# A change to a kernel

A Trainium2 kernel in raw Bass. Each change is traced through the code before it is run; then its result is given, and at the end why.

## The inputs

From the reference program:

~~~python
kernel_name = 'mk_gnn_resnorm_d2_gnn_r32_2c7373'
~~~

The reference program's inputs, by name, type and shape:

~~~text
x: float32 [3125, 256]
src: int32 [50000]
dst: int32 [50000]
edge_attr_3: float32 [50000, 3]
edge_weight: float32 [50000]
L0_gnn_Wn: float32 [3, 256, 256]
L0_gnn_bn: float32 [3, 256]
L0_gnn_Ws: float32 [3, 256, 256]
L0_gnn_bs: float32 [3, 256]
L1_gnn_W: float32 [256, 256]
L1_gnn_a_src: float32 [8, 32]
L1_gnn_a_dst: float32 [8, 32]
L1_gnn_edge_W: float32 [256, 3]
L1_gnn_edge_b: float32 [256]
L1_gnn_bias: float32 [256]
~~~

## The kernel

This version passes the check below. Parts that the changes do not touch are left out, as marked.

~~~python
from contextlib import ExitStack
import numpy as np
import concourse.bass as bass
from concourse import mybir
F32 = mybir.dt.float32
BF16 = mybir.dt.bfloat16
I32 = mybir.dt.int32
ALU = mybir.AluOpType
ACT = mybir.ActivationFunctionType
X = mybir.AxisListType.X
P = 128
SHIFT = 7
N = 3125
D = 256
E = 50000
HOPS = 3
HEADS = 8
HD = D // HEADS
EF = 3
NW = 26
HI = 32
USED = (N + P - 1) // P
EP = 125
EC = E // EP
U = 8
NC = 416
assert EP * EC == E and EC % U == 0 and NC % 16 == 0 and NC % U == 0 and NW % 2 == 0
assert NC >= (E + USED * (P - 1)) // P and NW * P >= N
REC = 8
HX = D + HEADS
NB = NC // 16
LAG = 2
BIG = 1.0e38
EPS = 1e-5
def build(nc, x, src, dst, edge_attr, edge_weight, Wn, bn, Ws, bs, W, a_src, a_dst, edge_W, edge_b, bias, out,
          debug=()):
    dbg = dict(debug)
    with ExitStack() as ctx:
        def sb(name, shape, dt=F32, where=ctx):
            return where.enter_context(nc.sbuf_tensor(name, shape, dt))
        def sem(name):
            return ctx.enter_context(nc.semaphore(name))
        def dram(name, shape):
            return nc.dram_tensor(name, shape, F32, kind="Internal").ap()
        rows_dram = [dram("rows_by_src", [P * NC, REC]), dram("rows_by_dst", [P * NC, REC])]
        h_dram = [dram("h_even", [NW * P, D]), dram("h_odd", [NW * P, D])]
# ... lines 47 to 50 left out
        identf = sb("identf", [P, P])
# ... lines 52 to 61 left out
        wT = sb("wT", [P, 2 * HOPS + 1, 2, D])
        bias6 = sb("bias6", [6, HOPS, D], BF16)
        ew36 = sb("ew36", [36, D], BF16)
        onesb = sb("onesb", [6, P], BF16)
# ... lines 66 to 74 left out
        TERMS = 2 * EP + P + 1
# ... lines 76 to 86 left out
        BW = HOPS * D
# ... lines 88 to 112 left out
        acc = sb("acc", [P, NW, HX])
        hcur = sb("hcur", [P, NW, D])
        x0 = sb("x0", [P, NW, HX])
        stg = sb("stg", [P, 2, 2 * D])
        stgT = sb("stgT", [P, 2, 2 * D])
        elu = sb("elu", [P, 2, 2 * D])
# ... lines 119 to 143 left out
        bank = [ctx.enter_context(nc.psum_tensor(f"bank{i}", [P, 512], F32)) for i in range(8)]
# ... lines 145 to 158 left out
        s_d = sem("vector_step")
# ... lines 160 to 178 left out
        s_x = sem("x_loaded")
# ... lines 180 to 184 left out
        s_x0z = sem("x_tail_cleared")
        s_clr = sem("acc_cleared")
        s_g = [sem(f"rows_gathered{i}") for i in range(U)]
        s_oneh = sem("onehot_made")
        s_mm = sem("chunk_summed")
        s_add = sem("chunk_added")
        s_stg = sem("window_staged")
        s_stT = sem("window_transposed")
        s_stTs = sem("window_transpose_stored")
        s_lin = sem("window_multiplied")
        s_ea = sem("elu_parts")
        s_em = sem("elu_min")
        s_new = sem("window_done")
        s_hst = sem("h_stored")
        s_ln = sem("layer_norm_step")
        s_sq = sem("layer_norm_root")
        s_ss = sem("s_gathered")
        s_eaT = sem("features_transposed")
# ... lines 203 to 220 left out
        s_dbg = sem("dbg")
        def nodes(t, cols=None):
            return t.rearrange("(w p) d -> p w d", p=P)
        def windows(engine, row, c, n):
            return nc.values_load_multi_w_load_instructions(
                row[0:1, bass.ds(c, n)], engines=(engine,), min_val=0, max_val=NW - 1,
                skip_runtime_bounds_check_because="a count of the USED windows, less one")[1]
        groups = EC // U
        def split(eng, parts, full, sem_, q):
            for i in range(3):
                nc.vector.tensor_copy(parts[i], full).then_inc(sem_, 1)
                eng.wait_ge(sem_, q + 2 * i + 1)
                if i < 2:
                    nc.vector.tensor_tensor(full, full, parts[i], ALU.subtract).then_inc(sem_, 1)
                    eng.wait_ge(sem_, q + 2 * i + 2)
        def turn(k):
            return k if k < HOPS else k + 1
        FULLW = N // P
        zero_tile = ohlo[:, 0:NC * REC * 2 // P, :].bitcast(F32).rearrange("p a b -> p (a b)")
        LN_STEPS = 6
        AL_ENDS = 6
        AL_CARRY = 17
        dotT = dot[:, :, :].rearrange("p (b c) h -> p b (c h)", b=NB)
        sdeT = sde[:, :, :].rearrange("p (b c) h -> p b (c h)", b=NB)
        brk3 = brk.rearrange("p (b e) -> p b e", b=NB)
        block = ctx.enter_context(nc.Block())
        @block.sync
        def _(sp):
# ... lines 249 to 266 left out
            for a in range(3):
                sp.dma_start(bias6[2 * a:2 * a + 2, :, :], b_parts[:, a, :, :]).then_inc(s_small, 16)
            sp.wait_ge(s_split, 11)
            for a in range(3):
# ... lines 271 to 282 left out
                sp.dma_start(recs[k][:, 0:NC, :], rows_dram[k].rearrange("(p c) k -> p c k", p=P)).then_inc(s_back, 16)
            sp.wait_ge(s_x0z, 2)
            for t in (x0, hcur):
                sp.dma_start(t[:, 0:FULLW, 0:D], x[0:FULLW * P, :].rearrange("(w p) d -> p w d", p=P)).then_inc(s_x, 16)
                sp.dma_start(t[0:N - FULLW * P, FULLW, 0:D], x[FULLW * P:N, :]).then_inc(s_x, 16)
            for k in range(HOPS - 1):
                sp.wait_ge(s_new, NW * (k + 1))
                sp.dma_start(nodes(h_dram[k]), hcur[:, :, :]).then_inc(s_hst, 16)
            sp.wait_ge(s_new, NW * (HOPS + 1))
            sp.dma_start(nodes(hh_dram), x0[:, :, 0:D]).then_inc(s_hst, 16)
            sp.wait_ge(s_ln, LN_STEPS + 2)
            sp.dma_start(nodes(ss_dram), s_src[:, :, :]).then_inc(s_hst, 16)
            sp.wait_ge(s_al, AL_ENDS)
            sp.dma_start(edge_dram, ends[:, :, :].rearrange("p b k -> p (b k)")).then_inc(s_end, 16)
            sp.wait_ge(s_end, 16)
# ... lines 298 to 302 left out
            for c in range(16):
                sp.dma_start(cin[c * HEADS:(c + 1) * HEADS, :, :].rearrange("p b k -> p (b k)"),
                             carry_dram[:, c * NB * 2:(c + 1) * NB * 2]).then_inc(s_end, 16)
            sp.wait_ge(s_ln, 2 * LN_STEPS + 6)
            sp.dma_start(out[0:FULLW * P, :].rearrange("(w p) d -> p w d", p=P), hcur[:, 0:FULLW, :]).then_inc(s_out, 16)
            sp.dma_start(out[FULLW * P:N, :], hcur[0:N - FULLW * P, FULLW, :]).then_inc(s_out, 16)
            sp.wait_ge(s_out, 32)
        @block.gpsimd
        def _(pool):
            pool.memset(identf[:, :], 0.0).then_inc(s_lane, 1)
            pool.memset(ones[:, :], 1.0).then_inc(s_lane, 1)
            pool.iota(iota_i[:, :], [[1, NC]], base=0, channel_multiplier=0).then_inc(s_lane, 1)
            pool.iota(lane_i[:, :], [[1, 1]], base=0, channel_multiplier=1).then_inc(s_lane, 1)
            pool.wait_ge(s_lane, 4)
            pool.affine_select(out=identf[:, :], in_=identf[:, :], compare_op=ALU.not_equal, fill=1.0, base=0,
                               pattern=[[-1, P]], channel_multiplier=1).then_inc(s_lane, 1)
            pool.affine_select(out=tri[:, :], in_=ones[:, :], compare_op=ALU.is_gt, fill=0.0, base=0,
                               pattern=[[-1, P]], channel_multiplier=1).then_inc(s_lane, 1)
            pool.affine_select(out=triu[:, :], in_=ones[:, :], compare_op=ALU.is_gt, fill=0.0, base=0,
                               pattern=[[1, P]], channel_multiplier=-1).then_inc(s_lane, 1)
            pool.wait_ge(s_fill, 1 + 32)
            pool.wait_ge(s_rec, 6)
            for k in range(2):
                with pool.Fori(0, groups // 2) as t:
                    for h in range(2):
                        g = 2 * t + h
                        pool.wait_ge(s_leave, g + groups * k + 1)
                        pool.wait_ge(s_pos, g + groups * k + 1)
                        pool.nop(nofuse=True)
                        for j in range(U):
                            pool.indirect_dma_start(
# ... lines 334 to 336 left out
                                in_offset=None).then_inc(s_scat[h], 16)
            def gather(p, t, table, ring, first):
                for j in range(U):
                    if ring is not None and not first:
                        pool.wait_ge(s_mm, ring * NC + (t - 1) * U + j + 1)
                        pool.nop(nofuse=True)
                    if j % 4 == 0:
                        pool.wait_ge(s_idx, p * (2 * NC // U + 2) + 2 * t + j // 4 + 1)
                        pool.nop(nofuse=True)
                    o = gath[:, j, :] if ring is not None else gath[:, j, 0:HEADS]
                    pool.indirect_dma_start(
                        out=o, out_offset=None, in_=table,
                        in_offset=bass.IndirectOffsetOnAxis(ap=idx[:, j:j + 1], axis=0)).then_inc(s_g[j], 16)
            for k in range(HOPS):
                if k >= 1:
                    pool.wait_ge(s_hst, 16 * k)
                gather(k, 0, x if k == 0 else h_dram[k - 1], k, k == 0)
                with pool.Fori(1, NC // U) as t:
                    gather(k, t, x if k == 0 else h_dram[k - 1], k, False)
            pool.wait_ge(s_hst, 16 * (HOPS + 1))
            pool.nop(nofuse=True)
            with pool.Fori(0, NC // U) as t:
                gather(HOPS, t, ss_dram, None, False)
            gather(HOPS + 1, 0, hh_dram, HOPS, False)
            with pool.Fori(1, NC // U) as t:
                gather(HOPS + 1, t, hh_dram, HOPS, False)
        @block.tensor
        def _(pe):
# ... lines 365 to 374 left out
            for k in range(2):
                def count(t, start, stop):
                    pe.wait_ge(s_oh, k * (groups + 1) + t + 2)
                    for j in range(0, U, 4):
                        i = pe.matmul(bank[0][:, :], ohhi[0:EP, bass.ds(t * U + j, 4), :].rearrange("p c k -> p (c k)"),
                                      ohlo[0:EP, bass.ds(t * U + j, 4), :].rearrange("p c k -> p (c k)"),
                                      start=start and j == 0, stop=stop and j == U - 4, skip_group_check=True)
                    return i
                pe.wait_ge(s_wT, 2 * HOPS + 1)
                count(0, True, False)
                with pe.Fori(1, groups - 1) as t:
                    count(t, False, False)
                count(groups - 1, False, True).then_inc(s_hist, 1)
                pe.wait_ge(s_part, 4 * k + 4)
                pe.matmul(bank[1][0:HI, 0:P], fold[:, :], blocks[:, :], start=True, stop=True).then_inc(s_sum, 1)
# ... lines 390 to 398 left out
                def spread(t, s, n, cold):
# ... lines 400 to 416 left out
                    yield
                def rank_step(t, first, last=False):
                    for s in range(2):
                        n = 2 * (groups * k + t) + s
                        pe.wait_ge(s_hiTs, n + 1)
                        if not first:
                            pe.wait_ge(s_rank, n - 1)
                        ahead = iter(()) if last and s else spread(t + s, 1 - s, n + 1, first and s == 0)
                        for half in range(2):
                            pe.wait_ge(s_tab, (EC // 2 + 1) * k + U // 2 * t + 2 * s + half + 1)
                            for j in (2 * half, 2 * half + 1):
                                pe.matmul(bank[7 * s][0:EP, j * P:(j + 1) * P], ohhiT[:, 4 * s + j, :],
                                          table[:, half, :], start=True, stop=True,
                                          skip_group_check=True).then_inc(s_look, 1)
                            for j in (2 * half, 2 * half + 1):
                                c = t * U + 4 * s + j
                                i = pe.matmul(bank[2][0:HI, 0:P],
                                              ohhi[0:EP, bass.ds(c, 1), :].rearrange("p c k -> p (c k)"),
                                              ohlo[0:EP, bass.ds(c, 1), :].rearrange("p c k -> p (c k)"),
                                              start=False, stop=False, skip_group_check=True)
                            i.then_inc(s_upd, 1)
                            next(ahead, None)
                for _ in spread(0, 0, 2 * groups * k, k == 0):
                    pass
                rank_step(0, k == 0)
                with pe.Fori(1, groups - 1) as t:
                    rank_step(t, False)
                rank_step(groups - 1, False, True)
            pe.wait_ge(s_rank, 4 * groups)
            def sum_chunks(k, t, first):
                for j in range(U):
                    n = k * NC + t * U + j
                    pe.wait_ge(s_g[j], 16 * (turn(k) * (NC // U) + t + 1))
                    pe.wait_ge(s_oneh, n + 1)
                    if not (first and j < 4):
                        pe.wait_ge(s_add, n - 3)
                    pe.matmul(bank[j % 4][:, 0:D], onehot[:, j % 4, :], gath[:, j, :], start=True,
                              stop=True).then_inc(s_mm, 1)
            def dense(k, t, first):
                parts = 4 if k < HOPS else 2
                for s in range(2):
                    n = k * NW + 2 * t + s
                    pe.wait_ge(s_stg, n + 1)
                    if not first:
                        pe.wait_ge(s_stTs, n - 1)
                    for q in range(parts):
                        i = pe.transpose(bank[4 + s][:, q * P:(q + 1) * P], stg[:, s, q * P:(q + 1) * P], identf[:, :])
                    i.then_inc(s_stT, 1)
                for s in range(2):
                    n = k * NW + 2 * t + s
                    pe.wait_ge(s_stTs, n + 1)
                    if not first:
                        pe.wait_ge(s_new, n - 1)
                    for q in range(parts):
                        i = pe.matmul(bank[6 + s][:, 0:D], stgT[:, s, q * P:(q + 1) * P],
                                      wT[:, 2 * k + q // 2, q % 2, :], start=q == 0, stop=k == HOPS and q == parts - 1)
                    if k < HOPS:
                        i = pe.matmul(bank[6 + s][:, 0:D], onesb[:, :], bias6[:, k, :], start=False, stop=True)
                    i.then_inc(s_lin, 1)
            pe.wait_ge(s_small, 16 * (2 * HOPS + 5 + 12))
            for k in range(HOPS):
                sum_chunks(k, 0, k == 0)
                with pe.Fori(1, NC // U) as t:
                    sum_chunks(k, t, False)
                dense(k, 0, k == 0)
                with pe.Fori(1, NW // 2) as t:
                    dense(k, t, False)
            dense(HOPS, 0, False)
            with pe.Fori(1, NW // 2) as t:
                dense(HOPS, t, False)
            def transpose_features(g, s):
                pe.wait_ge(s_fst, g + 1)
                pe.wait_ge(s_fsl, g + 1)
                pe.nop(nofuse=True)
                for j in range(4):
                    i = pe.transpose(bank[s][0:36, 0:2 * P].bitcast(BF16)[:, j * P:(j + 1) * P], fst[:, 4 * s + j, 0:36],
                                     identb[:, :])
                i.then_inc(s_eaT, 1)
            def score(t, first):
                ws = windows(mybir.EngineType.PE, win_next, t * U, U) if not first else (
                    (None, *windows(mybir.EngineType.PE, win_next, 1, U - 1)))
                for j in range(U):
                    n = t * U + j
                    if not (first and j < 2):
                        pe.wait_ge(s_oneh, HOPS * NC + n - 1)
                    pe.transpose(bank[2 + j % 2][:, 0:P // 2].bitcast(BF16), fst[:, j, 36:37].broadcast_to([P, P]),
                                 identb[:, :]).then_inc(s_lrow, 1)
                    if j % 4 == 0:
                        pe.wait_ge(s_eaTs, 2 * t + j // 4 + 1)
                    if not (first and j < 2):
                        pe.wait_ge(s_relu, n - 1)
                    pe.matmul(bank[4 + j % 2][:, 0:D], eaT[:, j // 4, (j % 4) * P:(j % 4 + 1) * P], ew36[:, :],
                              start=True, stop=True).then_inc(s_enc, 1)
                    if not (first and j == 0):
                        look_up(n - 1, (j - 1) % U, ws[j], first and 1 <= j < 3)
                    if j % 4 == 1:
                        transpose_features(2 * t + j // 4 + 1, 1 - j // 4)
            def look_up(n, j, w, cold):
                pe.wait_ge(s_oneh, HOPS * NC + n + 1)
                if not cold:
                    pe.wait_ge(s_em, (HOPS - 1) * NW + n - 1)
                    pe.wait_ge(s_sde, n - 1)
                for i in range(3):
                    mm = pe.matmul(bank[6 + j % 2][:, 0:HX], onehotb[:, j % 4, :],
                                   h_parts[i][:, bass.ds(w, 1), :].rearrange("p c k -> p (c k)"),
                                   start=i == 0, stop=i == 2)
                mm.then_inc(s_hd_, 1)
# ... lines 524 to 540 left out
            def attend(t):
                for j in range(U):
                    n = HOPS * NC + t * U + j
                    pe.wait_ge(s_val, t * U + j + 1)
                    pe.wait_ge(s_vx, t * U + j + 1)
                    pe.wait_ge(s_oneh, NC + n + 1)
                    pe.wait_ge(s_add, n - 3)
                    pe.matmul(bank[4 + j % 4][:, 0:HX], onehot[:, j % 4, :], val[:, j % 4, :], start=True,
                              stop=True).then_inc(s_mm, 1)
# ... lines 550 to 552 left out
        def _(act):
            for m in range(2 * HOPS + 1):
                act.wait_ge(s_wT_pe, m + 1)
                nc.scalar.copy(wT[:, m, :, :].rearrange("p a o -> p (a o)"), bank[m % 2][:, :]).then_inc(s_wT, 1)
            for k in range(2):
                act.wait_ge(s_seed, k + 1)
                nc.scalar.copy(table[:, 0, :], bank[2][0:HI, 0:P]).then_inc(s_tab, 1)
                def stage(c, j):
                    nc.scalar.copy(kst[0:EP, j:j + 4], key_f[0:EP, bass.ds(c, 4)]).then_inc(s_kst, 1)
                stage(0, 0)
                stage(4, 4)
                def store_hiT(g, s):
                    act.wait_ge(s_hiT, g + 1)
                    nc.scalar.copy(ohhiT[:, 4 * s:4 * s + 4, :],
                                   bank[3 + s][0:HI, 0:4 * EP].rearrange("p (a e) -> p a e", a=4)).then_inc(s_hiTs, 1)
                def step(t, last=False):
                    for j in range(U):
                        if j % 4 == 2:
                            act.wait_ge(s_eq, 5 * (2 * (groups * k + t) + j // 4) + 4)
                            act.nop(nofuse=True)
                            stage((t + 1) * U + j - 2, j - 2)
                        if j % 2:
                            act.wait_ge(s_upd, EC // 2 * k + U // 2 * t + j // 2 + 1)
                            nc.scalar.copy(table[:, (j // 2 + 1) % 2, :], bank[2][0:HI, 0:P]).then_inc(s_tab, 1)
                        if j % 4 == 1 and not (last and j == 5):
                            store_hiT(2 * (groups * k + t) + j // 4 + 1, 1 - j // 4)
                store_hiT(2 * groups * k, 0)
                step(0)
                with act.Fori(1, groups - 1) as t:
                    step(t)
                step(groups - 1, True)
            def dense(k, t):
                parts = 4 if k < HOPS else 2
                for s in range(2):
                    n = k * NW + 2 * t + s
                    act.wait_ge(s_stT, n + 1)
                    nc.scalar.copy(stgT[:, s, 0:parts * P], bank[4 + s][:, 0:parts * P]).then_inc(s_stTs, 1)
                if k < HOPS - 1:
                    for s in range(2):
                        n = k * NW + 2 * t + s
                        act.wait_ge(s_em, n + 1)
                        nc.scalar.activation(elu[:, s, 0:D], bank[6 + s][:, 0:D], ACT.Relu).then_inc(s_ea, 1)
                        nc.scalar.activation(elu[:, s, D:2 * D], elu[:, s, D:2 * D], ACT.Exp).then_inc(s_ea, 1)
            def stage_idx(p, t, h, first=False):
                if not (first and p == 0):
                    for j in range(4 * h, 4 * h + 4):
                        act.wait_ge(s_g[j], 16 * (p * (NC // U) + t))
                    act.nop(nofuse=True)
                if p == HOPS and not first:
                    nc.scalar.copy(s_sb[:, bass.ds((t - 1) * U + 4 * h, 4), :],
                                   gath[:, 4 * h:4 * h + 4, 0:HEADS]).then_inc(s_ss, 1)
                r, col = (recs[0], 1) if p < HOPS else (recs[1], 0)
                nc.scalar.copy(idx[:, 4 * h:4 * h + 4],
                               r[:, bass.ds(t * U + 4 * h, 4), col].bitcast(I32)).then_inc(s_idx, 1)
            act.wait_ge(s_back, 32)
            act.wait_ge(s_lo7, 2)
            for k in range(HOPS + 1):
                if k < HOPS:
                    stage_idx(k, 0, 0, True)
                    stage_idx(k, 0, 1, True)
                    with act.Fori(0, NC // U) as t:
                        stage_idx(k, t + 1, 0)
                        stage_idx(k, t + 1, 1)
                with act.Fori(0, NW // 2) as t:
                    dense(k, t)
                if k == HOPS - 1:
                    act.wait_ge(s_ln, 4)
                    nc.scalar.activation(stat[:, :, 2], stat[:, :, 1], ACT.Sqrt).then_inc(s_sq, 1)
            act.wait_ge(s_lo7, 3)
            def stage_recs(c, j):
                e = recs[1][:, bass.ds(c, 4), 2:8].bitcast(BF16)
                nc.scalar.copy(fst[:, j:j + 4, 36], lo_s[:, bass.ds(c, 4)]).then_inc(s_fsl, 1)
                for a in range(3):
                    i = nc.scalar.copy(fst[:, j:j + 4, 12 * a:12 * a + 12].rearrange("p c (b f) -> p c b f", b=3),
                                       e[:, :, 4 * a:4 * a + 4].unsqueeze(2).broadcast_to([P, 4, 3, 4]))
                i.then_inc(s_fst, 1)
# ... lines 629 to 632 left out
            def keep_s_dst(n, j):
                act.wait_ge(s_hd_, n + 1)
                act.nop(nofuse=True)
                nc.scalar.copy(sde[:, bass.ds(n, 1), :].rearrange("p c h -> p (c h)"),
                               bank[6 + j % 2][:, D:HX]).then_inc(s_sde, 1)
            def store_features(g, s):
                act.wait_ge(s_eaT, g + 1)
                nc.scalar.copy(eaT[:, s, :], bank[s][0:36, 0:2 * P].bitcast(BF16)).then_inc(s_eaTs, 1)
            def score(t):
                for j in range(U):
                    n = t * U + j
                    act.wait_ge(s_enc, n + 1)
                    if not (isinstance(t, int) and j < 4):
                        act.wait_ge(s_em, (HOPS - 1) * NW + n - 3)
                    nc.scalar.activation(encr[:, j % 4, :], bank[4 + j % 2][:, 0:D], ACT.Relu).then_inc(s_relu, 1)
                    if not (isinstance(t, int) and j == 0):
                        keep_s_dst(n - 1, (j - 1) % U)
                    if j % 4 == 2:
                        store_features(2 * t + j // 4 + 1, 1 - j // 4)
                    if j % 4 == 3:
                        stage_recs((t + 1) * U + j - 3, j - 3)
                        stage_idx(HOPS, t + 1, j // 4)
# ... lines 655 to 670 left out
            def attend(t):
                for j in range(U):
                    n = t * U + j
                    act.wait_ge(s_mm, HOPS * NC + n - 3)
                    act.nop(nofuse=True)
                    nc.scalar.copy(val[:, j % 4, D:HX], s_sb[:, bass.ds(n, 1), :].rearrange("p c h -> p (c h)")
                                   ).then_inc(s_vx, 1)
                    if j % 4 == 3:
                        stage_idx(HOPS + 1, t + 1, j // 4)
# ... lines 680 to 687 left out
        def _(dve):
# ... lines 689 to 829 left out
            def sum_chunks(k, t):
                row = win_late[0 if k < HOPS else 1]
                if isinstance(t, int):
                    ws = [None] * LAG + list(windows(mybir.EngineType.DVE, row, LAG, U - LAG))
                else:
                    ws = windows(mybir.EngineType.DVE, row, t * U, U)
                for j in range(U):
                    n = k * NC + t * U + j
                    c = t * U + j
                    cold = isinstance(t, int) and k == 0
                    m = n if k < HOPS else n + NC
                    if not (cold and j < 4):
                        dve.wait_ge(s_mm, n - 3)
                    if k < HOPS:
                        v.tensor_scalar(onehot[:, j % 4, :], iota_f[:, 0:P], lo_s[:, bass.ds(c, 1)],
                                        recs[0][:, bass.ds(c, 1), 2], ALU.is_equal, ALU.mult).then_inc(s_oneh, 1)
                    else:
                        v.tensor_scalar(onehot[:, j % 4, :], iota_f[:, 0:P], lo_s[:, bass.ds(c, 1)], None,
                                        ALU.is_equal).then_inc(s_oneh, 1)
                        dve.wait_ge(s_g[j], 16 * (turn(k) * (NC // U) + t + 1))
                        v.tensor_tensor(val[:, j % 4, 0:D].rearrange("p (h d) -> p h d", h=HEADS),
                                        gath[:, j, :].rearrange("p (h d) -> p h d", h=HEADS),
                                        s_sb[:, bass.ds(c, 1), :].rearrange("p c h -> p (c h)").unsqueeze(2)
                                        .broadcast_to([P, HEADS, HD]), ALU.mult).then_inc(s_val, 1)
                    if not (isinstance(t, int) and j < LAG):
                        add(k, n - LAG, (j - LAG) % U, ws[j])
            def add(k, n, j, w):
                wide = D if k < HOPS else HX
                b = bank[j % 4] if k < HOPS else bank[4 + j % 4]
                dve.wait_ge(s_mm, n + 1)
                dve.wait_ge(s_add, n) if not (isinstance(n, int) and n == 0) else None
                a = acc[:, bass.ds(w, 1), 0:wide].rearrange("p c d -> p (c d)")
                v.tensor_tensor(a, a, b[:, 0:wide], ALU.add).then_inc(s_add, 1)
            def dense(k, t, first):
                parts = 2 if k < HOPS else 1
                for s in range(2):
                    w = 2 * t + s
                    n = k * NW + w
                    if not first:
                        dve.wait_ge(s_stT, n - 1)
                    if k < HOPS:
                        v.tensor_copy(stg[:, s, 0:D], acc[:, bass.ds(w, 1), 0:D].rearrange("p c d -> p (c d)")
                                      ).then_inc(s_d, 1)
                        v.tensor_copy(stg[:, s, D:2 * D], hcur[:, bass.ds(w, 1), :].rearrange("p c d -> p (c d)")
                                      ).then_inc(s_stg, 1)
                    else:
                        v.tensor_copy(stg[:, s, 0:D], hcur[:, bass.ds(w, 1), :].rearrange("p c d -> p (c d)")
                                      ).then_inc(s_stg, 1)
                for s in range(2):
                    w = 2 * t + s
                    n = k * NW + w
                    h = hcur[:, bass.ds(w, 1), :].rearrange("p c d -> p (c d)")
                    y = bank[6 + s][:, 0:D]
                    xw = x0[:, bass.ds(w, 1), 0:D].rearrange("p c d -> p (c d)")
                    dve.wait_ge(s_lin, n + 1)
                    if k < HOPS - 1:
                        if not first:
                            dve.wait_ge(s_new, n - 1)
                        v.tensor_scalar(elu[:, s, D:2 * D], y, 0.0, None, ALU.min).then_inc(s_em, 1)
                    elif k == HOPS - 1:
                        v.tensor_tensor(h, xw, y, ALU.add).then_inc(s_new, 1)
                    else:
                        v.tensor_copy(xw, y).then_inc(s_new, 1)
                if k < HOPS - 1:
                    for s in range(2):
                        w = 2 * t + s
                        n = k * NW + w
                        dve.wait_ge(s_ea, 2 * n + 2)
                        v.scalar_tensor_tensor(out=hcur[:, bass.ds(w, 1), :].rearrange("p c d -> p (c d)"),
                                               in0=elu[:, s, D:2 * D], scalar=-1.0, in1=elu[:, s, 0:D],
                                               op0=ALU.add, op1=ALU.add).then_inc(s_new, 1)
            def layer_norm(q, r):
                sq = acc[:, :, 0:D]
                mean, var, root, inv = (stat[:, :, i] for i in range(4))
                v.tensor_reduce(mean, hcur[:, :, :], X, ALU.add).then_inc(s_ln, 1)
                dve.wait_ge(s_ln, q + 1)
                v.tensor_scalar(mean, mean, 1.0 / D, None, ALU.mult).then_inc(s_ln, 1)
                dve.wait_ge(s_ln, q + 2)
                mb = mean.unsqueeze(2).broadcast_to([P, NW, D])
                v.tensor_tensor(hcur[:, :, :], hcur[:, :, :], mb, ALU.subtract).then_inc(s_d, 1)
                dve.wait_ge(s_d, r + 1)
                v.tensor_tensor(sq, hcur[:, :, :], hcur[:, :, :], ALU.mult).then_inc(s_d, 1)
                dve.wait_ge(s_d, r + 2)
                v.tensor_reduce(var, sq, X, ALU.add).then_inc(s_ln, 1)
                dve.wait_ge(s_ln, q + 3)
                v.tensor_scalar(var, var, 1.0 / D, EPS, ALU.mult, ALU.add).then_inc(s_ln, 1)
                dve.wait_ge(s_sq, 1 if q == 0 else 2)
                v.reciprocal(inv, root).then_inc(s_ln, 1)
                dve.wait_ge(s_ln, q + 5)
                v.tensor_tensor(hcur[:, :, :], hcur[:, :, :], inv.unsqueeze(2).broadcast_to([P, NW, D]),
                                ALU.mult).then_inc(s_ln, 1)
                dve.wait_ge(s_ln, q + 6)
            dve.wait_ge(s_x, 64)
            for k in range(HOPS):
                v.memset(acc[:, :, :], 0.0).then_inc(s_clr, 1)
                dve.wait_ge(s_clr, k + 1)
                sum_chunks(k, 0)
                with dve.Fori(1, NC // U) as t:
                    sum_chunks(k, t)
                ws = windows(mybir.EngineType.DVE, win_late[0], NC, LAG)
                for n in range(LAG):
                    add(k, k * NC + NC - LAG + n, U - LAG + n, ws[n])
                dve.wait_ge(s_add, NC * (k + 1))
                if k:
                    dve.wait_ge(s_hst, 16 * k)
                dense(k, 0, k == 0)
                with dve.Fori(1, NW // 2) as t:
                    dense(k, t, False)
            dve.wait_ge(s_new, HOPS * NW)
            R = 3 * 2 * groups + HOPS * NW
            layer_norm(0, R)
            R += 2
            dense(HOPS, 0, False)
            with dve.Fori(1, NW // 2) as t:
                dense(HOPS, t, False)
            dve.wait_ge(s_new, (HOPS + 1) * NW)
            h4 = x0[:, :, 0:D]
            pr = acc[:, :, 0:D]
            for i, (a, o) in enumerate(((asrc_b, s_src[:, :, :]), (adst_b, x0[:, :, D:HX]))):
                for w in range(2):
                    half = slice(w * NW // 2, (w + 1) * NW // 2)
                    v.tensor_tensor(pr[:, half, :], h4[:, half, :],
                                    a[:, :].unsqueeze(1).broadcast_to([P, NW // 2, D]), ALU.mult).then_inc(s_d, 1)
                    R += 1
                    dve.wait_ge(s_d, R)
                    for ww in range(w * NW // 2, (w + 1) * NW // 2):
                        ins = v.tensor_reduce(o[:, ww, :], pr[:, ww, :].rearrange("p (h d) -> p h d", h=HEADS),
                                              X, ALU.add)
                    ins.then_inc(s_ln, 1)
                    dve.wait_ge(s_ln, LN_STEPS + 2 * i + w + 1)
            los(1)
            full = dot[:, 0:NC // 2, :].rearrange("p c (a f) -> p (c a) f", f=4)
            v.tensor_copy(full, recs[1][:, 0:NC, 3:7]).then_inc(s_split, 1)
            dve.wait_ge(s_split, 12)
            rb = recs[1][:, 0:NC, 2:8].bitcast(BF16)
            split(dve, [rb[:, :, 4 * i:4 * i + 4] for i in range(3)], full, s_split, 12)
            v.tensor_copy(lo_s[:, NC:NC + U], lo_s[:, NC - U:NC]).then_inc(s_lo7, 1)
            dve.wait_ge(s_lo7, 3)
            dve.wait_ge(s_hst, 16 * (HOPS + 1))
            split(dve, [h_parts[i][:, :, :] for i in range(3)], x0[:, :, :], s_split, 17)
            def score(t):
                for j in range(U):
                    n = t * U + j
                    cold = isinstance(t, int)
                    dve.wait_ge(s_lrow, n + 1)
                    if not (cold and j < 4):
                        dve.wait_ge(s_hd_, n - 3)
                    v.tensor_scalar(onehotb[:, j % 4, :], bank[2 + j % 2][:, 0:P // 2].bitcast(BF16), lane_f[:, 0:1], None,
                                    ALU.is_equal).then_inc(s_oneh, 1)
                    if not (cold and j < 2):
                        multiply(n - 2, (j - 2) % U)
                    if not (cold and j < 3):
                        take_dot(n - 3, (j - 3) % U)
            def multiply(n, j):
                dve.wait_ge(s_relu, n + 1)
                dve.wait_ge(s_sde, n + 1)
                v.tensor_tensor(prod[:, j % 4, :], encr[:, j % 4, :], bank[6 + j % 2][:, 0:D],
                                ALU.mult).then_inc(s_em, 1)
            def take_dot(n, j):
                dve.wait_ge(s_em, (HOPS - 1) * NW + n + 1)
                v.tensor_reduce(dot[:, bass.ds(n, 1), :].rearrange("p c h -> p (c h)"),
                                prod[:, j % 4, :].rearrange("p (h d) -> p h d", h=HEADS), X, ALU.add).then_inc(s_dot, 1)
# ... lines 992 to 1014 left out
            K = dotT
# ... lines 1016 to 1124 left out
_INS = ['x', 'src', 'dst', 'edge_attr_3', 'edge_weight', 'L0_gnn_Wn', 'L0_gnn_bn', 'L0_gnn_Ws', 'L0_gnn_bs',
        'L1_gnn_W', 'L1_gnn_a_src', 'L1_gnn_a_dst', 'L1_gnn_edge_W', 'L1_gnn_edge_b', 'L1_gnn_bias']
def kernel(**inputs):
# ... lines 1128 to 1131 left out
    for name in _INS:
        a = np.ascontiguousarray(inputs[name])
        arrays[f"in_{name}"] = a
        args.append(nc.dram_tensor(f"in_{name}", a.shape, mybir.dt.from_np(a.dtype), kind="ExternalInput").ap())
    out = nc.dram_tensor("out_0", (N, D), F32, kind="ExternalOutput").ap()
# ... lines 1137 to 1140 left out
~~~

## The check

Each version is built for the chip and then run in the instruction-level simulator with its race detector on. The run must end, and the outputs must be finite and agree with the reference within bounds. A version can fail by a data race, a semaphore race, a deadlock, NaN or inf, wrong values, a read of memory that it has not written, or a refusal by the build. The simulator fills memory that was never written with NaN and refuses most reads of bytes that still belong to an earlier tile.

## Change 1, to the kernel above

~~~diff
--- before.py
+++ after.py
@@ -188,12 +188,18 @@
         s_oneh = sem("onehot_made")
         s_mm = sem("chunk_summed")
         s_add = sem("chunk_added")
+        s_ostg = sem("own_staged")
+        s_oT = sem("own_transposed")
+        s_oTs = sem("own_transpose_stored")
+        s_oL = sem("own_multiplied")
+        s_own = sem("own_stored")
+        s_z = sem("window_summed")
         s_stg = sem("window_staged")
         s_stT = sem("window_transposed")
         s_stTs = sem("window_transpose_stored")
         s_lin = sem("window_multiplied")
         s_ea = sem("elu_parts")
-        s_em = sem("elu_min")
+        s_em = sem("elu_exp_less_1")
         s_new = sem("window_done")
         s_hst = sem("h_stored")
         s_ln = sem("layer_norm_step")
@@ -237,6 +243,7 @@
             return k if k < HOPS else k + 1
         FULLW = N // P
         zero_tile = ohlo[:, 0:NC * REC * 2 // P, :].bitcast(F32).rearrange("p a b -> p (a b)")
+        STORED = 16 * NW // 2
         LN_STEPS = 6
         AL_ENDS = 6
         AL_CARRY = 17
@@ -286,9 +293,11 @@
                 sp.dma_start(t[:, 0:FULLW, 0:D], x[0:FULLW * P, :].rearrange("(w p) d -> p w d", p=P)).then_inc(s_x, 16)
                 sp.dma_start(t[0:N - FULLW * P, FULLW, 0:D], x[FULLW * P:N, :]).then_inc(s_x, 16)
             for k in range(HOPS - 1):
-                sp.wait_ge(s_new, NW * (k + 1))
-                sp.dma_start(nodes(h_dram[k]), hcur[:, :, :]).then_inc(s_hst, 16)
-            sp.wait_ge(s_new, NW * (HOPS + 1))
+                with sp.Fori(0, NW // 2) as t:
+                    sp.wait_ge(s_new, NW * k + 2 * t + 2)
+                    sp.dma_start(nodes(h_dram[k])[:, bass.ds(2 * t, 2), :],
+                                 hcur[:, bass.ds(2 * t, 2), :]).then_inc(s_hst, 16)
+            sp.wait_ge(s_z, NW * (HOPS + 1))
             sp.dma_start(nodes(hh_dram), x0[:, :, 0:D]).then_inc(s_hst, 16)
             sp.wait_ge(s_ln, LN_STEPS + 2)
             sp.dma_start(nodes(ss_dram), s_src[:, :, :]).then_inc(s_hst, 16)
@@ -349,11 +358,11 @@
                         in_offset=bass.IndirectOffsetOnAxis(ap=idx[:, j:j + 1], axis=0)).then_inc(s_g[j], 16)
             for k in range(HOPS):
                 if k >= 1:
-                    pool.wait_ge(s_hst, 16 * k)
+                    pool.wait_ge(s_hst, STORED * k)
                 gather(k, 0, x if k == 0 else h_dram[k - 1], k, k == 0)
                 with pool.Fori(1, NC // U) as t:
                     gather(k, t, x if k == 0 else h_dram[k - 1], k, False)
-            pool.wait_ge(s_hst, 16 * (HOPS + 1))
+            pool.wait_ge(s_hst, STORED * (HOPS - 1) + 32)
             pool.nop(nofuse=True)
             with pool.Fori(0, NC // U) as t:
                 gather(HOPS, t, ss_dram, None, False)
@@ -443,8 +452,10 @@
                     rank_step(t, False)
                 rank_step(groups - 1, False, True)
             pe.wait_ge(s_rank, 4 * groups)
-            def sum_chunks(k, t, first):
+            def sum_chunks(k, t, first, side=None):
                 for j in range(U):
+                    if j == 4 and side is not None:
+                        side()
                     n = k * NC + t * U + j
                     pe.wait_ge(s_g[j], 16 * (turn(k) * (NC // U) + t + 1))
                     pe.wait_ge(s_oneh, n + 1)
@@ -452,38 +463,65 @@
                         pe.wait_ge(s_add, n - 3)
                     pe.matmul(bank[j % 4][:, 0:D], onehot[:, j % 4, :], gath[:, j, :], start=True,
                               stop=True).then_inc(s_mm, 1)
-            def dense(k, t, first):
-                parts = 4 if k < HOPS else 2
-                for s in range(2):
-                    n = k * NW + 2 * t + s
-                    pe.wait_ge(s_stg, n + 1)
-                    if not first:
-                        pe.wait_ge(s_stTs, n - 1)
-                    for q in range(parts):
-                        i = pe.transpose(bank[4 + s][:, q * P:(q + 1) * P], stg[:, s, q * P:(q + 1) * P], identf[:, :])
-                    i.then_inc(s_stT, 1)
-                for s in range(2):
-                    n = k * NW + 2 * t + s
-                    pe.wait_ge(s_stTs, n + 1)
-                    if not first:
-                        pe.wait_ge(s_new, n - 1)
-                    for q in range(parts):
-                        i = pe.matmul(bank[6 + s][:, 0:D], stgT[:, s, q * P:(q + 1) * P],
-                                      wT[:, 2 * k + q // 2, q % 2, :], start=q == 0, stop=k == HOPS and q == parts - 1)
-                    if k < HOPS:
-                        i = pe.matmul(bank[6 + s][:, 0:D], onesb[:, :], bias6[:, k, :], start=False, stop=True)
-                    i.then_inc(s_lin, 1)
+            def own_transpose(k, w, first):
+                pe.wait_ge(s_ostg, k * NW + w + 1)
+                if not first:
+                    pe.wait_ge(s_oTs, k * NW + w)
+                for q in range(2):
+                    i = pe.transpose(bank[4][:, q * P:(q + 1) * P], stg[:, 0, q * P:(q + 1) * P], identf[:, :])
+                i.then_inc(s_oT, 1)
+            def own_multiply(k, w, first):
+                pe.wait_ge(s_oTs, k * NW + w + 1)
+                if not first:
+                    pe.wait_ge(s_own, k * NW + w)
+                for q in range(2):
+                    pe.matmul(bank[6][:, 0:D], stgT[:, 0, q * P:(q + 1) * P], wT[:, 2 * k + 1, q, :],
+                              start=q == 0, stop=False)
+                pe.matmul(bank[6][:, 0:D], onesb[:, :], bias6[:, k, :], start=False, stop=True).then_inc(s_oL, 1)
+            def hop(k, w, first):
+                sum_chunks(k, 2 * w, first, lambda: own_transpose(k, w, first))
+                sum_chunks(k, 2 * w + 1, False, lambda: own_multiply(k, w, first))
+            def transpose(k, w, s, cold):
+                n = k * NW + w
+                pe.wait_ge(s_stg, n + 1)
+                if not cold:
+                    pe.wait_ge(s_stTs, n - 1)
+                for q in range(2):
+                    i = pe.transpose(bank[4 + s][:, q * P:(q + 1) * P], stg[:, s, q * P:(q + 1) * P], identf[:, :])
+                i.then_inc(s_stT, 1)
+            def multiply(k, w, s, cold):
+                n = k * NW + w
+                pe.wait_ge(s_stTs, n + 1)
+                if not cold:
+                    pe.wait_ge(s_z, n - 1)
+                for q in range(2):
+                    i = pe.matmul(bank[6 + s][:, 0:D], stgT[:, s, q * P:(q + 1) * P], wT[:, 2 * k, q, :],
+                                  start=q == 0, stop=q == 1)
+                i.then_inc(s_lin, 1)
+            def dense(k):
+                def pair(t, cold, last=False):
+                    transpose(k, 2 * t + 1, 1, cold)
+                    multiply(k, 2 * t, 0, cold)
+                    if not last:
+                        transpose(k, 2 * t + 2, 0, False)
+                    multiply(k, 2 * t + 1, 1, cold)
+                if k < HOPS:
+                    pe.wait_ge(s_own, (k + 1) * NW)
+                transpose(k, 0, 0, k == 0)
+                pair(0, k == 0)
+                with pe.Fori(1, NW // 2 - 1) as t:
+                    pair(t, False)
+                pair(NW // 2 - 1, False, True)
             pe.wait_ge(s_small, 16 * (2 * HOPS + 5 + 12))
             for k in range(HOPS):
-                sum_chunks(k, 0, k == 0)
-                with pe.Fori(1, NC // U) as t:
-                    sum_chunks(k, t, False)
-                dense(k, 0, k == 0)
-                with pe.Fori(1, NW // 2) as t:
-                    dense(k, t, False)
-            dense(HOPS, 0, False)
-            with pe.Fori(1, NW // 2) as t:
-                dense(HOPS, t, False)
+                if k:
+                    pe.wait_ge(s_stTs, k * NW)
+                    pe.wait_ge(s_z, k * NW)
+                hop(k, 0, k == 0)
+                with pe.Fori(1, NW) as w:
+                    hop(k, w, False)
+                dense(k)
+            dense(HOPS)
             def transpose_features(g, s):
                 pe.wait_ge(s_fst, g + 1)
                 pe.wait_ge(s_fsl, g + 1)
@@ -581,18 +619,52 @@
                 with act.Fori(1, groups - 1) as t:
                     step(t)
                 step(groups - 1, True)
-            def dense(k, t):
-                parts = 4 if k < HOPS else 2
-                for s in range(2):
-                    n = k * NW + 2 * t + s
-                    act.wait_ge(s_stT, n + 1)
-                    nc.scalar.copy(stgT[:, s, 0:parts * P], bank[4 + s][:, 0:parts * P]).then_inc(s_stTs, 1)
-                if k < HOPS - 1:
-                    for s in range(2):
-                        n = k * NW + 2 * t + s
-                        act.wait_ge(s_em, n + 1)
-                        nc.scalar.activation(elu[:, s, 0:D], bank[6 + s][:, 0:D], ACT.Relu).then_inc(s_ea, 1)
-                        nc.scalar.activation(elu[:, s, D:2 * D], elu[:, s, D:2 * D], ACT.Exp).then_inc(s_ea, 1)
+            def hop(k, w):
+                stage_idx(k, 2 * w + 1, 0)
+                act.wait_ge(s_oT, k * NW + w) if not (k == 0 and isinstance(w, int)) else None
+                act.nop(nofuse=True)
+                h = hcur[:, bass.ds(w, 1), :].rearrange("p c d -> p (c d)")
+                nc.scalar.copy(stg[:, 0, 0:D], h).then_inc(s_ostg, 1)
+                stage_idx(k, 2 * w + 1, 1)
+                act.wait_ge(s_oT, k * NW + w + 1)
+                nc.scalar.copy(stgT[:, 0, 0:D], bank[4][:, 0:D]).then_inc(s_oTs, 1)
+                stage_idx(k, 2 * w + 2, 0)
+                act.wait_ge(s_oL, k * NW + w + 1)
+                act.nop(nofuse=True)
+                nc.scalar.copy(h, bank[6][:, 0:D]).then_inc(s_own, 1)
+                stage_idx(k, 2 * w + 2, 1)
+            def stage(k, w, s, cold=False):
+                if not cold:
+                    act.wait_ge(s_stT, k * NW + w - 1)
+                    act.nop(nofuse=True)
+                nc.scalar.copy(stg[:, s, 0:D], (acc if k < HOPS else hcur)[:, bass.ds(w, 1), 0:D]
+                               .rearrange("p c d -> p (c d)")).then_inc(s_stg, 1)
+            def store_T(k, w, s, cold=False):
+                n = k * NW + w
+                act.wait_ge(s_stT, n + 1)
+                if not cold:
+                    act.wait_ge(s_lin, n - 1)
+                nc.scalar.copy(stgT[:, s, 0:D], bank[4 + s][:, 0:D]).then_inc(s_stTs, 1)
+            def dense(k):
+                def step(w, s, cold, more=2):
+                    if more > 0:
+                        store_T(k, w + 1, 1 - s, cold)
+                    if more > 1:
+                        stage(k, w + 2, s)
+                    if k < HOPS - 1:
+                        act.wait_ge(s_z, k * NW + w + 1)
+                        nc.scalar.activation(elu[:, s, D:2 * D], elu[:, s, 0:D], ACT.Exp).then_inc(s_ea, 1)
+                act.wait_ge(s_add, NC * (k + 1)) if k < HOPS else act.wait_ge(s_ln, LN_STEPS)
+                stage(k, 0, 0, k == 0)
+                stage(k, 1, 1, k == 0)
+                store_T(k, 0, 0, k == 0)
+                step(0, 0, k == 0)
+                step(1, 1, False)
+                with act.Fori(1, NW // 2 - 1) as t:
+                    step(2 * t, 0, False)
+                    step(2 * t + 1, 1, False)
+                step(NW - 2, 0, False, 1)
+                step(NW - 1, 1, False, 0)
             def stage_idx(p, t, h, first=False):
                 if not (first and p == 0):
                     for j in range(4 * h, 4 * h + 4):
@@ -610,11 +682,11 @@
                 if k < HOPS:
                     stage_idx(k, 0, 0, True)
                     stage_idx(k, 0, 1, True)
-                    with act.Fori(0, NC // U) as t:
-                        stage_idx(k, t + 1, 0)
-                        stage_idx(k, t + 1, 1)
-                with act.Fori(0, NW // 2) as t:
-                    dense(k, t)
+                    act.wait_ge(s_x, 64) if k == 0 else act.wait_ge(s_hst, STORED * k)
+                    hop(k, 0)
+                    with act.Fori(1, NW) as w:
+                        hop(k, w)
+                dense(k)
                 if k == HOPS - 1:
                     act.wait_ge(s_ln, 4)
                     nc.scalar.activation(stat[:, :, 2], stat[:, :, 1], ACT.Sqrt).then_inc(s_sq, 1)
@@ -860,44 +932,44 @@
                 dve.wait_ge(s_add, n) if not (isinstance(n, int) and n == 0) else None
                 a = acc[:, bass.ds(w, 1), 0:wide].rearrange("p c d -> p (c d)")
                 v.tensor_tensor(a, a, b[:, 0:wide], ALU.add).then_inc(s_add, 1)
-            def dense(k, t, first):
-                parts = 2 if k < HOPS else 1
-                for s in range(2):
-                    w = 2 * t + s
+            def dense(k):
+                def at(t, w):
+                    return t[:, bass.ds(w, 1), 0:D].rearrange("p c d -> p (c d)")
+                def total(w, s, cold):
                     n = k * NW + w
-                    if not first:
-                        dve.wait_ge(s_stT, n - 1)
-                    if k < HOPS:
-                        v.tensor_copy(stg[:, s, 0:D], acc[:, bass.ds(w, 1), 0:D].rearrange("p c d -> p (c d)")
-                                      ).then_inc(s_d, 1)
-                        v.tensor_copy(stg[:, s, D:2 * D], hcur[:, bass.ds(w, 1), :].rearrange("p c d -> p (c d)")
-                                      ).then_inc(s_stg, 1)
-                    else:
-                        v.tensor_copy(stg[:, s, 0:D], hcur[:, bass.ds(w, 1), :].rearrange("p c d -> p (c d)")
-                                      ).then_inc(s_stg, 1)
-                for s in range(2):
-                    w = 2 * t + s
+                    dve.wait_ge(s_lin, n + 1)
+                    if k == HOPS:
+                        v.tensor_copy(at(x0, w), bank[6 + s][:, 0:D]).then_inc(s_z, 1)
+                        return
+                    if not cold:
+                        dve.wait_ge(s_new, n - 1)
+                    v.tensor_tensor(elu[:, s, 0:D], bank[6 + s][:, 0:D], at(hcur, w), ALU.add).then_inc(s_z, 1)
+                def finish(w, s):
                     n = k * NW + w
-                    h = hcur[:, bass.ds(w, 1), :].rearrange("p c d -> p (c d)")
-                    y = bank[6 + s][:, 0:D]
-                    xw = x0[:, bass.ds(w, 1), 0:D].rearrange("p c d -> p (c d)")
-                    dve.wait_ge(s_lin, n + 1)
-                    if k < HOPS - 1:
-                        if not first:
-                            dve.wait_ge(s_new, n - 1)
-                        v.tensor_scalar(elu[:, s, D:2 * D], y, 0.0, None, ALU.min).then_inc(s_em, 1)
-                    elif k == HOPS - 1:
-                        v.tensor_tensor(h, xw, y, ALU.add).then_inc(s_new, 1)
-                    else:
-                        v.tensor_copy(xw, y).then_inc(s_new, 1)
-                if k < HOPS - 1:
-                    for s in range(2):
-                        w = 2 * t + s
-                        n = k * NW + w
-                        dve.wait_ge(s_ea, 2 * n + 2)
-                        v.scalar_tensor_tensor(out=hcur[:, bass.ds(w, 1), :].rearrange("p c d -> p (c d)"),
-                                               in0=elu[:, s, D:2 * D], scalar=-1.0, in1=elu[:, s, 0:D],
-                                               op0=ALU.add, op1=ALU.add).then_inc(s_new, 1)
+                    if k == HOPS - 1:
+                        dve.wait_ge(s_z, n + 1)
+                        v.tensor_tensor(at(hcur, w), elu[:, s, 0:D], at(x0, w), ALU.add).then_inc(s_new, 1)
+                        return
+                    dve.wait_ge(s_ea, n + 1)
+                    v.tensor_scalar(elu[:, s, D:2 * D], elu[:, s, D:2 * D], 1.0, -1.0, ALU.min, ALU.add).then_inc(s_em, 1)
+                    dve.wait_ge(s_em, n + 1)
+                    v.scalar_tensor_tensor(out=at(hcur, w), in0=elu[:, s, 0:D], scalar=0.0, in1=elu[:, s, D:2 * D],
+                                           op0=ALU.max, op1=ALU.add).then_inc(s_new, 1)
+                if k == HOPS:
+                    with dve.Fori(0, NW // 2) as t:
+                        total(2 * t, 0, False)
+                        total(2 * t + 1, 1, False)
+                    return
+                dve.wait_ge(s_own, (k + 1) * NW)
+                total(0, 0, k == 0)
+                total(1, 1, k == 0)
+                finish(0, 0)
+                with dve.Fori(1, NW // 2) as t:
+                    total(2 * t, 0, False)
+                    finish(2 * t - 1, 1)
+                    total(2 * t + 1, 1, False)
+                    finish(2 * t, 0)
+                finish(NW - 1, 1)
             def layer_norm(q, r):
                 sq = acc[:, :, 0:D]
                 mean, var, root, inv = (stat[:, :, i] for i in range(4))
@@ -921,6 +993,8 @@
                 dve.wait_ge(s_ln, q + 6)
             dve.wait_ge(s_x, 64)
             for k in range(HOPS):
+                if k:
+                    dve.wait_ge(s_stg, NW * k)
                 v.memset(acc[:, :, :], 0.0).then_inc(s_clr, 1)
                 dve.wait_ge(s_clr, k + 1)
                 sum_chunks(k, 0)
@@ -930,19 +1004,13 @@
                 for n in range(LAG):
                     add(k, k * NC + NC - LAG + n, U - LAG + n, ws[n])
                 dve.wait_ge(s_add, NC * (k + 1))
-                if k:
-                    dve.wait_ge(s_hst, 16 * k)
-                dense(k, 0, k == 0)
-                with dve.Fori(1, NW // 2) as t:
-                    dense(k, t, False)
+                dense(k)
             dve.wait_ge(s_new, HOPS * NW)
-            R = 3 * 2 * groups + HOPS * NW
+            R = 3 * 2 * groups
             layer_norm(0, R)
             R += 2
-            dense(HOPS, 0, False)
-            with dve.Fori(1, NW // 2) as t:
-                dense(HOPS, t, False)
-            dve.wait_ge(s_new, (HOPS + 1) * NW)
+            dense(HOPS)
+            dve.wait_ge(s_z, (HOPS + 1) * NW)
             h4 = x0[:, :, 0:D]
             pr = acc[:, :, 0:D]
             for i, (a, o) in enumerate(((asrc_b, s_src[:, :, :]), (adst_b, x0[:, :, D:HX]))):
@@ -965,7 +1033,7 @@
             split(dve, [rb[:, :, 4 * i:4 * i + 4] for i in range(3)], full, s_split, 12)
             v.tensor_copy(lo_s[:, NC:NC + U], lo_s[:, NC - U:NC]).then_inc(s_lo7, 1)
             dve.wait_ge(s_lo7, 3)
-            dve.wait_ge(s_hst, 16 * (HOPS + 1))
+            dve.wait_ge(s_hst, STORED * (HOPS - 1) + 32)
             split(dve, [h_parts[i][:, :, :] for i in range(3)], x0[:, :, :], s_split, 17)
             def score(t):
                 for j in range(U):
~~~

### Trace

1. The diff in order.
   - Semaphores: six added, of which s_ostg, s_oT, s_oTs, s_oL and s_own serve the own-feature product and s_z the window sum.
   - `STORED = 16 * NW // 2`.
   - SP: h_dram stores in 13 pieces on s_hst; the hh store waits on s_z.
   - Pool: new s_hst thresholds.
   - PE: `side` hook, own_transpose (bank 4), own_multiply (bank 6), hop, and a pipelined dense (banks 4 to 7).
   - ACT: hop and dense, now writing stg, stgT, hcur and the Exp half of elu.
   - DVE: total/finish dense, memset guarded by s_stg, s_hst wait removed, `R` reduced.

2. Constants. NW = 26, NC // U = 52, groups = 50, so one hop w covers chunks 2w and 2w+1, and 26 of them cover all 52. STORED = 208 = 13 stores of 16. Two hops give 416; hh and ss add 32; both rewritten final waits use 448. s_z counts 4 × 26 = 104, the hh threshold. s_em gets one increment per window for k = 0, 1, so 52 = (HOPS-1)*NW, the offset that score still uses. The old dense put 78 on s_d; they are gone and `R = 3 * 2 * groups` drops exactly HOPS*NW.

3. Does the new stage_idx schedule keep the index count? hop(k, w) stages 2w+1 in halves 0, 1 and 2w+2 in halves 0, 1. With t = 0 staged beforehand that is t = 0..52, 106 increments, equal to `2 * NC // U + 2`. The order is unchanged, so gather's s_idx thresholds still name the right half.

4. Can hop deadlock? Take k=0, w=0. ACT stages t=1 half 0 after s_g[0..3] reaches 16, then copies hcur to stg (s_ostg = 1). PE runs chunk 0, j=0..3, then waits s_ostg 1; no later PE work is needed for it. ACT stages t=1 half 1 from gathers 4..7 of t=0, which need no PE result at k=0, then waits s_oT 1.
   For w=13, gathers of t=26 need s_mm only from chunk 25, already issued. ACT's stage of t=2w+2 half 0 needs gathers j=0..3 of 2w+1, needing matmuls j=0..3 of 2w, issued before own_transpose. s_oL comes at j=4 of 2w+1, before which PE needs only those gathers. Half 1 then needs gathers 4..7 of 2w+1, whose indices were staged earlier and whose matmuls belong to chunk 2w. At w=25 the last stage is t=52 as before. Every wait points backward.

5. Own-product buffers. stg slot 0 is rewritten only after `act.wait_ge(s_oT, k * NW + w)`. stgT slot 0 was last read by own_multiply w-1, and ACT waited s_oL for it. Bank 4 is rewritten after s_oTs k*NW+w, bank 6 after s_own k*NW+w. At k=1 PE first waits s_stTs 26 and s_z 26, closing the dense readers of banks 4 and 6. At k=0 own_transpose also follows s_ostg, which ACT issues after its store_hiT reads of bank 4. The weights match: the old q=2,3 used wT[2k+1] for hcur, and dense now uses wT[2k] for acc. Bias rides in the own group, once.

6. hcur ownership. At k=0 ACT reads it after s_x 64; SP had waited for the tail clears. For k=1, 2 ACT waits s_hst STORED*k, so all stores of the old rows have landed before `nc.scalar.copy(h, bank[6]...)`. DVE reads hcur only after s_own (k+1)*NW. Does the removed DVE s_hst wait leave finish racing a store? No: ACT's s_hst wait precedes s_own, so the order carries over. SP's piece t waits s_new NW*k+2t+2, and finish increments in window order, so windows 2t and 2t+1 are complete.
   Several stores share s_hst, and a partial count names no store; the Trainium skill's DMA page warns of this. The waits on it are at 208k and 448, totals of everything issued until then: hop 1's stores need s_new above 26, which needs gathers held behind 208. Nothing can fill the count early.

7. Pipelined dense, k=0. PE order is T0, T1, M0, T2, M1, T3, M2. ACT order is S0, S1, store 0, then store 1, S2, Exp 0, store 2, S3, Exp 1. T2 needs s_stg 3, which precedes Exp 0 on ACT. M1 needs s_stTs 2, available. Exp 1 needs s_z 2, from total(1) after M1. DVE runs total 0, 1, finish 0, total 2, finish 1; total(2) needs M2, which needs T3, staged by S3 before Exp 1; finish 1 needs Exp 1. No cycle.
   Middle, t=6: T13, M12, T14, M13. T14 needs S14, issued in step(12) after store 13, which needs T13 and s_lin 12 (M11), all earlier. Last: the PE loop ends with T24; the last pair does T25, M24, M25; ACT stages up to 25 from step(23), stores 25 in step(24). DVE totals reach 25, and finish 25 stands outside. Counts are 26 everywhere.

8. Slot reuse in dense. S(w+2) waits s_stT k*NW+w+1: T(w) done. store_T waits s_lin n-1: M(n-2) done. Transpose waits s_stTs n-1, multiply s_z n-1: the bank's reader n-2 done. The cold skips apply to w=0, 1 at k=0: bank 4 and bank 6 were emptied in hop, and PE waits s_own 26; bank 7's rank readers are behind s_rank; the left-out spread lines show no more about bank 5. total waits s_new n-1 before rewriting an elu slot; Exp waits s_z n+1, behind that, so its half is free too. In finish, s_em n+1 separates the two DVE steps.

9. acc. Previously DVE staged it; now ACT reads it. ACT waits s_add NC*(k+1) first, and the memset waits `s_stg, NW * k`. layer_norm's sq overwrites acc after s_new 78, behind s_z, s_lin, s_stTs, s_stT and s_stg. dense(HOPS) reads hcur after s_ln 6, the sixth layer_norm increment, and ACT's Sqrt precedes dense(HOPS), so s_ln can get there.

10. Arithmetic and legality. z = bank + hcur; result max(z, 0) + (min(exp z, 1) - 1) equals ELU. Could Exp overflow to inf? Only for z above about 88, and nothing printed suggests such sizes. ACT reads of PSUM at fp32 are legal.

11. Left over. SP's store has a register wait and register offsets on both sides with no nop, unlike Pool; the Trainium skill does not say that this fails. Any s_new, s_ea or s_d reader in the left-out lines 1016 to 1124 cannot be judged. Later banks: PE's last s_stTs waits free 4 and 5; look_up on 6 and 7 follows s_oneh, issued by DVE after s_z 104.

12. No suspicion leads to a failure. The riskiest access is ACT overwriting hcur with the own product while stores of the previous layer might be in flight; `act.wait_ge(s_hst, STORED * k)` closes it, and s_own closes the DVE side. The forecast is that the version passes, with some risk in unseen semaphore readers and the register-addressed SP store.

Verdict before the run: it passes the check (chance of passing: 86 in 100).

### Result

The version passed the check.

## Why change 1 passed

A near version failed with a semaphore race:

~~~text
SemaphoreRace: DVE (I-6989) waits for semaphore $167 h_stored >= 432, which can be met by SP (I-154) (incremented it to 432) and also by SP (I-156) (incremented it to 448): on hardware the wait may pass after either.
~~~

From that version to this one:

~~~diff
--- before.py
+++ after.py
@@ -1034,5 +1034,5 @@
             v.tensor_copy(lo_s[:, NC:NC + U], lo_s[:, NC - U:NC]).then_inc(s_lo7, 1)
             dve.wait_ge(s_lo7, 3)
-            dve.wait_ge(s_hst, STORED * (HOPS - 1) + 16)
+            dve.wait_ge(s_hst, STORED * (HOPS - 1) + 32)
             split(dve, [h_parts[i][:, :, :] for i in range(3)], x0[:, :, :], s_split, 17)
             def score(t):
~~~

The tightest place is DVE's `split(dve, [h_parts[i][:, :, :] for i in range(3)], x0[:, :, :], s_split, 17)`. It subtracts in place in `x0`, which SP's store to `hh_dram` reads. SP issues that store and then the one to `ss_dram`, waiting on `s_ln` between them but not on the first store. Both add 16 to `s_hst`, after 2 × 208 = 416 from the hop stores.

At 432, the near version asked for one of two stores in flight. The message says the wait "can be met by SP (I-154)" at 432 "and also by SP (I-156)" at 448. The instructions are likely the `hh_dram` and `ss_dram` stores. The Trainium skill's DMA page says why this matters: engines finish independently, so the second store's early increments can fill the first one's count. Then the subtraction could overwrite `x0` bytes not yet read (not run).

`STORED * (HOPS - 1) + 32` is 448, the sum of everything issued, so both stores must finish. The earlier `16 * (HOPS + 1)` was 64, likewise the whole sum. Pool waits for the same total, and the 208 and 416 waits are totals because later stores cannot be issued before them.

The rule comes from the message and the DMA page: a wait on a semaphore shared by DMAs must count every increment that is ordered neither after the wait nor after the increments it counts.

On a chip. No chip run of this version is shown, and a pass in the simulator leaves that open.

The trace in hindsight. The forecast was right. Step 6 decided it: "The waits on it are at 208k and 448, totals of everything issued until then" is exactly what the near version lost. Step 2's recount of 448 supplies the number. The riskiest place named in step 12 was a different one, `hcur`, and it is closed as stated.

One slip in step 7: "the PE loop ends with T24". Its last trip, t = 11, runs T23, M22, T24, M23, so it ends with M23; nothing follows from it. Step 4's "before which PE needs only those gathers" is also too narrow: before `s_oL` PE also runs j = 4..7 of chunk 2w and waits for `s_oTs`. The indices of those gathers were staged in hop w-1, and ACT's copy into `stgT` precedes its `s_oL` wait, so the conclusion stands.

Step 11's doubts about left-out readers of `s_new`, `s_ea` and `s_d`, and about the SP store without a nop, are settled for the simulator only. Step 8 leaves bank 5 partly to the left-out `spread`.

To carry over. When a change splits or renumbers DMAs that share a semaphore, check that each wait counts every increment that is ordered neither after the wait nor after the increments it counts; a count that covers only the store of interest can be filled by the next one if nothing orders that one so.
